# A change to a kernel

A Trainium2 kernel in Tile. Each change is traced through the code before it is run; then its result is given, and at the end why.

## The inputs

From the reference program:

~~~python
kernel_name = 'mk_seq_preln_d1_jaxref_r4_48d2ce'
~~~

The reference program's inputs, by name, type and shape:

~~~text
L0_attn_x: float32 [4, 2048, 256]
L0_attn_ln_w: float32 [256]
L0_attn_ln_b: float32 [256]
L0_attn_W_in: float32 [256, 1024]
L0_attn_conv_w: float32 [512, 1, 4]
L0_attn_conv_b: float32 [512]
L0_attn_W_xproj: float32 [512, 144]
L0_attn_W_dt: float32 [16, 512]
L0_attn_b_dt: float32 [512]
L0_attn_A_log: float32 [512, 64]
L0_attn_D: float32 [512]
L0_attn_W_out: float32 [512, 256]
L0_ffn_w_gate: int32 [768, 256]
L0_ffn_w_up: int32 [768, 256]
L0_ffn_w_down: int32 [256, 768]
~~~

## The kernel

This version passes the check below. Parts that the changes do not touch are left out, as marked.

~~~python
import numpy as np
from collections import deque
from contextlib import ExitStack
import concourse.bass as bass
import concourse.tile as tile
import concourse.bacc as _bacc
from concourse import mybir
from concourse.bass_utils import run_bass_kernel_spmd
from concourse.masks import make_identity
from concourse._compat import with_exitstack
F32 = mybir.dt.float32
BF16 = mybir.dt.bfloat16
I32 = mybir.dt.int32
AF = mybir.ActivationFunctionType
ALU = mybir.AluOpType
PSUM = bass.MemoryType.PSUM
DRAM = bass.MemoryType.DRAM
P = 128
T = 512
DM = 256
DI = 512
NS = 64
HID = 768
EPS = 1e-5
NRING = 3
NA = 4
NPS = 4
EXP_LN = "natural_log_exp_and_others"
LAT = {"PE": 195, "ACT": 137, "DVE": 150, "POOL": 150, "SP": 0, ("ACT", "PE"): 190, ("DVE", "DVE"): 130}
SLOPE = 17.0
LEAD = 170.0
LAG = -230.0
C_PACE = 1.25
CIN = 4
AHEAD = 3000.0
TICK = 10240 / 3
WARM = 3060
KEEP = 5200
D_SPAN = (8, 244)
MUL_MARGIN = 0
MUL_LEAD = 330.0
W_STEP = 8
E_SPAN = (140, 200)
SPARE = {}
HOLD = 300.0
HOLD_TOL = 300.0
HOLD_ON = ("PE", "ACT")
WINDOW = 0
WIRE = 300.0
SCAN = 1130
TINY = 160
def lag(src, dst):
    return LAT.get((src, dst), 0.0 if src == dst else LAT[src])
class Buf:
    __slots__ = ("tag", "left", "t", "slot", "turn", "view")
    def __init__(self, tag, turn, view):
        self.tag, self.turn, self.view = tag, turn, view
        self.left, self.t, self.slot = 0, None, None
class Part(tuple):
    def __new__(cls, b, i, view):
        p = super().__new__(cls, (b, i))
        p.view = view
        return p
    @property
    def t(self):
        return self.view(self[0].t.rearrange("p a t -> p (a t)"))
class Op:
    __slots__ = ("eng", "cost", "fn", "step", "bufs", "wait", "succ", "est", "end", "idx", "kind", "key", "then", "cols")
class Planner:
    def __init__(self, phys, ordered, alias):
        self.phys, self.alias = phys, alias
        self.free = {k: [(0.0, None, i) for i in range(len(v))] for k, v in phys.items()}
        self.turns, self.next, self.taken = {}, {}, set()
        self.ordered = ordered
        self.writer, self.readers = {}, {}
        self.ops = []
        self.kind = "S"
    def buf(self, tag):
        tag, view = self.alias.get(tag, (tag, None))
        t = tag if tag in self.ordered else tag + self.kind
        b = Buf(tag, self.turns.get(t, 0), view)
        self.turns[t] = b.turn + 1
        return b
    def op(self, eng, cost, fn, r=(), w=(), alloc=(), step=0.0, after=(), cols=0):
        o = Op()
        o.cols = cols
        o.eng, o.cost, o.fn, o.step, o.kind = eng, cost, fn, step, self.kind
        o.succ, o.est, o.end, o.idx, o.key = [], 0.0, None, len(self.ops), None
        deps = set()
        bufs = []
        for k in tuple(r) + tuple(w) + tuple(alloc):
            b = k
            while isinstance(b, tuple):
                b = b[0]
            if isinstance(b, Buf) and b not in bufs:
                bufs.append(b)
                b.left += 1
        o.bufs = bufs
        for k in r:
            if k in self.writer:
                deps.add(self.writer[k])
        for k in w:
            if k in self.writer:
                deps.add(self.writer[k])
            deps.update(self.readers.get(k, ()))
        for k in r:
            self.readers.setdefault(k, []).append(o)
        for k in w:
            self.writer[k] = o
            self.readers[k] = []
        deps.discard(o)
        o.then = []
        o.wait = len(deps) + len(after)
        for d in after:
            d.then.append(o)
        for d in deps:
            d.succ.append(o)
        self.ops.append(o)
        return o
    def allocatable(self, o, kind_limit):
        t = 0.0
        for b in o.bufs:
            if b.t is not None:
                continue
            f = self.free[b.tag]
            if b.tag in self.ordered:
                d = b.turn - self.next.get(b.tag, 0)
                if not f or d and (d > WINDOW or len(f) <= SPARE.get(b.tag, 9)):
                    return None
            elif o.kind == "C":
                if not f:
                    return None
            elif len(f) < kind_limit or self.next.get(b.tag, 0) != b.turn:
                return None
            t = max(t, min(x[0] + (lag(x[1], o.eng) if x[1] else 0.0) for x in f))
        return t
    def commit(self, o, start, end):
        for b in o.bufs:
            if b.t is None:
                f = self.free[b.tag]
                f.sort(key=lambda x: x[0])
                b.slot = f.pop(0)[2]
                b.t = self.phys[b.tag][b.slot]
                if b.view:
                    b.t = b.view(b.t)
                if b.tag in self.ordered or o.kind == "D":
                    self.taken.add((b.tag, b.turn))
                    n = self.next.get(b.tag, 0)
                    while (b.tag, n) in self.taken:
# ... lines 150 to 156 left out
        for s in o.succ:
            s.est = max(s.est, end + lag(o.eng, s.eng))
            s.wait -= 1
            if not s.wait:
                self.ready[s.eng].append(s)
        for s in o.then:
            s.est = max(s.est, start)
            s.wait -= 1
            if not s.wait:
                self.ready[s.eng].append(s)
    def run(self, mul):
        clock = {e: 0.0 for e in ("PE", "ACT", "DVE", "POOL", "SP")}
        busy = dict(clock)
        wire = 0.0
        cols, recent = {}, deque()
        cur = 0
        self.ready = {e: [] for e in list(clock) + ["MUL"]}
        for o in self.ops:
            if not o.wait:
                self.ready[o.eng].append(o)
        left = len(self.ops)
        def bias(o):
            if o.kind == "S":
                return 0.0
            return max(LAG, min(LEAD, SLOPE * (o.step - cur)))
        while left:
            best = None
            for e, now in clock.items():
                pick = None
                cands = []
                due = 1e18
                for o in self.ready[e]:
                    t = self.allocatable(o, 2)
                    if t is None:
                        continue
                    t = max(now, o.est, t)
                    if e == "SP" and o.kind == "S":
                        t = max(t, wire - AHEAD)
                    if o.kind == "S":
                        due = min(due, t)
                    cands.append((o, t))
                for o, t in cands:
                    late = HOLD if e in HOLD_ON and o.kind != "S" and t + o.cost > due + HOLD_TOL else 0.0
                    sc = (t + bias(o) + late, o.idx)
                    if pick is None or sc < pick[0]:
                        pick = (sc, t, [o])
                if self.ready["MUL"] and (e == "POOL" or e == "DVE" and self.ready["MUL"][0].key[0] < 4):
                    m = min(self.ready["MUL"], key=lambda o: o.idx)
                    if e == "POOL":
                        ms = sorted(
                            (o for o in self.ready["MUL"] if o.key[0] == m.key[0]), key=lambda o: o.idx
                        )
                        sc = 0.0
                    else:
                        ms = [m]
                        sc = max(LAG, min(MUL_LEAD, SLOPE * (m.step - MUL_MARGIN - cur)))
                    t = max(now, max(o.est for o in ms))
                    sc = (t + sc, m.idx)
                    if pick is None or sc < pick[0]:
                        pick = (sc, t, ms)
                if pick and (best is None or pick[1] < best[1]):
                    best = (e, pick[1], pick[2])
            assert best, "no instruction can be placed"
            e, t, os = best
            if os[0].eng == "MUL":
                cost = 450 + 1012 * len(os) if e == "POOL" else 690
                mul(e, os)
                clock[e] = end = t + cost
                busy[e] += cost
                for o in os:
                    self.ready["MUL"].remove(o)
                    o.eng = e
                    self.commit(o, t, end)
                left -= len(os)
                continue
            o = os[0]
            self.ready[e].remove(o)
            cost, times = o.cost, 1
            if e == "PE":
                i = int(t / TICK)
                if cols.get(i - 1, 0) < WARM:
                    cost *= 2
                n = o.cols or o.cost * 2.4
                while recent and recent[0][0] < t - TICK:
                    recent.popleft()
                if o.key == "decay" and sum(c for _, c in recent) < KEEP:
                    times = 2
                    cost *= 2
                    n *= 2
                recent.append((t + cost, n))
                i = int((t + cost) / TICK)
                cols[i] = cols.get(i, 0) + n
            if e == "SP":
                clock[e] = t + 625
                wire = max(wire, t + 1275) + o.cost
                end = wire + 985
                busy[e] += o.cost
            else:
                clock[e] = end = t + cost
                busy[e] += cost
            if o.key == "scan":
                cur += 1
            self.commit(o, t, end)
# ... lines 260 to 289 left out
):
    nc = tc.nc
    B, L, _ = x.shape
    NQ = L // T
    ctx.enter_context(tc.manual_schedule())
    cp = ctx.enter_context(tc.tile_pool(name="cp", bufs=1))
    pp = ctx.enter_context(tc.tile_pool(name="pp", bufs=1, space=PSUM))
    dr = ctx.enter_context(tc.tile_pool(name="dr", bufs=1, space=DRAM))
    def tiles(tag, n, shape, dt=F32, pool=cp):
        return [pool.tile(shape, dt, tag="%s%d" % (tag, i), name="%s%d" % (tag, i)) for i in range(n)]
    phys = {
        "ring": tiles("ring", NRING, [P, 16, T]),
        "stk": tiles("stk", 2, [P, T], BF16),
        "w8": tiles("w8", 1, [P, 4, T]),
        "w4": tiles("w4", 4, [P, 2, T]),
        "w2": tiles("w2", 4, [P, T]),
        "pk": tiles("pk", 1, [P, 2, T], BF16),
        "xi": tiles("xi", 2, [P, T + 3]),
        "b2": tiles("b2", 2, [P, T]),
        "yl": tiles("yl", 2, [P, T]),
        "mm": tiles("mm", 1, [P, 8, 16, 8]),
# ... lines 311 to 315 left out
        "ps": tiles("ps", NPS, [P, T], F32, pp),
    }
    pl = Planner(phys, set(phys) - {"ps"}, {})
    op, buf = pl.op, pl.buf
    nc.scalar.preload_act_table_set(EXP_LN)
    def const(tag, shape, dt=F32):
        return cp.tile(shape, dt, tag=tag, name=tag)
    ident = const("ident", [P, P])
    make_identity(nc, ident)
    negi = const("negi", [P, P], BF16)
    nc.vector.tensor_scalar(negi, ident, -1.0, None, ALU.mult)
    zero = const("zero", [P, P], BF16)
    nc.vector.memset(zero, 0.0)
    win = const("win", [P, 2, 2 * DI])
    wxp = const("wxp", [P, 2, 3, 16])
# ... lines 331 to 346 left out
    cz = const("cz", [P, 32, 3, 16])
    carry = const("carry", [P, 256])
    ctail = const("ctail", [P, 4, 3])
    nc.gpsimd.memset(wxp.rearrange("p a b c -> p (a b c)"), 0.0)
    nc.gpsimd.memset(wdt, 0.0)
    for t in phys["stk"]:
        nc.gpsimd.memset(t, 0.0)
    nc.gpsimd.memset(cz.rearrange("p a b c -> p (a b c)"), 0.0)
    def dve(n=T, ptr=False, fast=False):
        return 140 + n * (0.52 if fast else 1.0417) + (61 if ptr else 0)
    def act(n=T, psum=False, ptr=0):
        return n * 0.834 + (70 if psum else 110) + 93 * ptr
    def load(dst, src, nbytes, r=(), w=(), **k):
        return op("SP", nbytes / WIRE, lambda: nc.sync.dma_start(dst(), src), r, w, **k)
    def store(dst, src, nbytes, r=(), w=(), **k):
        return op("SP", nbytes / WIRE, lambda: nc.sync.dma_start(dst, src()), r, w, **k)
    def tok(t):
        return t.t.rearrange("p a t -> p (a t)").rearrange("p (s c) -> p s c", s=4)
    def halves(t):
        return [(t, 0), (t, 1)]
    def job(pieces, reads, ev, alloc=()):
        ps = buf("ps")
        for i, (cost, f) in enumerate(pieces):
            op("PE", cost, lambda f=f: f(ps.t), reads, [ps], alloc=alloc if i == 0 else ())
        ev(ps)
    def framed(t, b):
        return t[:, b // 2, b % 2 : b % 2 + 2, :].rearrange("p a c -> p (a c)")
    def layer_norm(src, blocks=range(4), twice=False):
# ... lines 375 to 377 left out
        def sq():
            return lp.t[:, 16 : 16 + m * nb]
        def col(b):
            return b.t[:, 0 : m * nb]
        def mv():
            return lp.t[:, 0 : 2 * nb].rearrange("p (s c) -> p s c", c=2)
        def two(v):
            return v.rearrange("p (m s) -> p m s", m=m)
        def stats(j, s):
            st = buf("bst")
            op("DVE", 402, lambda: nc.vector.bn_stats(st.t, tok(src)[:, s, :]), [(src, s // 2)], [st])
            op("DVE", TINY, lambda: nc.vector.bn_aggr(mv()[:, j, :], st.t), [st], [(lp, 0, j)])
        for j, s in enumerate(blocks):
            stats(j, s)
        mk = [(lp, 0, j) for j in range(nb)]
        def var(i):
            op(
                "ACT", 180,
                lambda: nc.scalar.activation(
                    ve.t[:, i * nb : (i + 1) * nb], mv()[:, :, 1], AF.Copy,
                    bias=EPS * EPS if i else EPS, scale=1.0 + EPS if i else 1.0,
                ),
                mk, [(ve, i)],
            )
# ... lines 402 to 407 left out
        op(
            "DVE", TINY,
            lambda: nc.vector.scalar_tensor_tensor(sq(), sq(), -0.5, col(ve), ALU.mult, ALU.mult),
            [(lp, 1)] + vk, [(lp, 1)],
        )
        op(
            "DVE", TINY,
            lambda: nc.vector.scalar_tensor_tensor(col(rs), sq(), 1.5, col(rs), ALU.add, ALU.mult),
            [(lp, 1), rs], [rs],
        )
        op(
            "DVE", TINY,
            lambda: nc.vector.scalar_tensor_tensor(
                two(nm.t[:, 0 : m * nb]), mv()[:, None, :, 0].to_broadcast([P, m, nb]), -1.0,
# ... lines 422 to 425 left out
        return rs, nm
    def normalise(dst, src, sc, blocks=range(4), o=0, ro=None):
        rs, nm = sc
        o -= blocks[0]
        ro = o if ro is None else ro
        def one(s):
            op(
                "ACT", act(DM, ptr=2),
                lambda: nc.scalar.activation(
                    tok(dst)[:, s, :], tok(src)[:, s, :], AF.Identity,
                    bias=nm.t[:, o + s : o + s + 1], scale=rs.t[:, ro + s : ro + s + 1],
                ),
                [(src, s // 2), rs, nm], [(dst, s // 2)],
            )
        for s in blocks:
            one(s)
    def transposes(src, c, ev, blocks=range(4)):
        def one(s):
            return (
                110,
                lambda ps: nc.tensor.transpose(
                    ps[:, (s - blocks[0]) * P : (s - blocks[0] + 1) * P], tok(src)[:, s, c * P : (c + 1) * P], ident
                ),
            )
        job([one(s) for s in blocks], [(src, h) for h in sorted({s // 2 for s in blocks})], ev)
    def project(w, o, xT, ev, wk_=(), alloc=()):
        def one(c):
            return (
                860,
                lambda ps: nc.tensor.matmul(
                    ps, w[:, c, o : o + P], xT.t[:, c, :], start=(c == 0), stop=(c == 1)
                ),
            )
        job([one(c) for c in range(2)], [(xT, 0), (xT, 1)] + list(wk_), ev, alloc)
    R = 3
    rsum = [dr.tile([P, 4, DM], F32, tag="rsum%d" % i, name="rsum%d" % i) for i in range(R)]
    szd = [dr.tile([P, 4, T], F32, tag="szd%d" % i, name="szd%d" % i) for i in range(R)]
    qd = [dr.tile([P, 4, T], F32, tag="qd%d" % i, name="qd%d" % i) for i in range(R)]
    bcs = [dr.tile([P, T], F32, tag="bcs%d" % i, name="bcs%d" % i) for i in range(R)]
    dusc = [
        [dr.tile([2, P, T], F32, tag="dusc%d_%d" % (i, h), name="dusc%d_%d" % (i, h)) for h in range(2)]
        for i in range(R)
    ]
    dsc = [
        [dr.tile([P, 3, 2, T], BF16, tag="dsc%d_%d" % (i, h), name="dsc%d_%d" % (i, h)) for h in range(2)]
        for i in range(R)
    ]
    def part(b, i, n):
        return Part(b, i, lambda f: f[:, i * DM : i * DM + n])
# ... lines 475 to 504 left out
    def sel_cast(h, st):
        op(
            "DVE", dve(fast=True),
            lambda: nc.vector.tensor_copy(selb.rearrange("k p m -> k (p m)")[:, h * T : (h + 1) * T], st.t),
            [st], [("selb", h)],
        )
    def decay_rates(al):
        al2 = buf("w2")
        op(
            "DVE", dve(256, fast=True),
            lambda: nc.vector.tensor_copy(
                al2.t[:, 0:256].rearrange("p (j n d) -> p j d n", d=2, j=2),
                al.t[:, 0:256].rearrange("p (d j n) -> p j d n", d=2, j=2),
# ... lines 518 to 520 left out
        def one(j):
            return (
                110,
                lambda ps: nc.tensor.transpose(ps[:, j * P : (j + 1) * P], al2.t[:, j * P : (j + 1) * P], ident),
            )
        def ev(ps):
            op("ACT", act(256, True), lambda: nc.scalar.activation(a2f, ps.t[:, 0:256], AF.Exp), [ps], ["a2"])
        job([one(j) for j in range(2)], [al2], ev)
        op("DVE", dve(256, fast=True), lambda: nc.vector.tensor_scalar(a2f, a2f, -1.0, None, ALU.mult), ["a2"], ["a2"])
    def ffn_weights():
        raw = [part(stage, i, DM) for i in range(18)]
        def fetch(m, h):
            i = m * 6 + h * 3
            if m < 2:
                src = (w_gate, w_up)[m][h * 3 * P : (h + 1) * 3 * P, :].rearrange("(k p) n -> p k n", p=P)
            else:
                src = w_down[h * P : (h + 1) * P, :].rearrange("p (k n) -> p k n", k=3)
            dst = part(stage, i, 3 * DM)
            load(
                lambda: dst.t.bitcast(I32).rearrange("p (k n) -> p k n", k=3), src, 393216, w=raw[i : i + 3]
            )
        def one(i):
# ... lines 543 to 545 left out
            else:
                dst = wd[:, (k % 3) * 2 : (k % 3) * 2 + 2, (k // 3) * P : (k // 3 + 1) * P]
            key = raw[i]
            op(
                "DVE", dve(DM, fast=True),
                lambda: nc.vector.tensor_scalar(key.t, key.t.bitcast(I32), 1.0 / 127.0, None, ALU.mult),
                [key], [key],
            )
            def tr(c):
                return (
                    110,
                    lambda ps: nc.tensor.transpose(
                        ps[:, c * P : (c + 1) * P], key.t[:, c * P : (c + 1) * P], ident
                    ),
                )
            def ev(ps):
                op(
                    "ACT", act(DM, True),
                    lambda: nc.scalar.copy(dst, ps.t[:, 0:256].rearrange("p (c m) -> p c m", c=2)),
                    [ps], [("wgu", m, k) if m < 2 else ("wd", k // 3, k % 3)],
                )
            job([tr(0), tr(1)], [key], ev)
        for m in range(3):
            for h in range(2):
# ... lines 570 to 574 left out
    def load_x(n):
        b, q = n // NQ, n % NQ
        xt = buf("w4")
        xv = x[b, q * T : (q + 1) * T, :].rearrange("(s p) c -> p s c", p=P)
        if n == 0:
            for h in range(2):
                load(lambda h=h: tok(xt)[:, 2 * h : 2 * h + 2, :], xv[:, 2 * h : 2 * h + 2, :], 262144, w=[(xt, h)])
        else:
            load(lambda: tok(xt), xv, 524288, w=halves(xt))
        return xt
    def front(n):
# ... lines 586 to 588 left out
        rp = buf("s4")
        op("ACT", 180, lambda: nc.scalar.activation(rp.t[:, 0:4], rs.t[:, 0:4], AF.Copy, bias=1.0), [rs], [rp])
        xn = buf("w4")
        normalise(xn, xt, (rs, nm), o=4)
# ... lines 593 to 595 left out
        def ev_t(c):
            def ev(ps):
                op(
                    "ACT", act(T, True, 2),
                    lambda: nc.scalar.activation(
                        xnT.t[:, c, :], ps.t, AF.Identity, bias=lnb[:, c : c + 1], scale=lnw[:, c : c + 1]
                    ),
                    [ps, "lnw", "lnb"], [(xnT, c)],
                )
            return ev
# ... lines 606 to 608 left out
    def front_a(n):
# ... lines 610 to 612 left out
        def ev_x(k):
            def ev(ps):
                xi = buf("xi")
                if q == 0:
                    op("DVE", 60, lambda: nc.vector.memset(xi.t[:, 0:3], 0.0), [], [(xi, 0)])
                else:
                    op("ACT", 180, lambda: nc.scalar.copy(xi.t[:, 0:3], ctail[:, k, :]), [("ctail", k)], [(xi, 0)])
                op("ACT", act(T, True), lambda: nc.scalar.copy(xi.t[:, 3 : T + 3], ps.t), [ps], [(xi, 1)])
                if q < NQ - 1:
                    op("ACT", 180, lambda: nc.scalar.copy(ctail[:, k, :], ps.t[:, T - 3 : T]), [ps], [("ctail", k)])
                op(
                    "ACT", act(T, True, 2),
                    lambda: nc.scalar.activation(
                        ps.t, ps.t, AF.Identity, bias=cb[:, k : k + 1], scale=cw[:, k, 3:4]
                    ),
                    [ps, "cw", "cb"], [ps],
                )
                def tap(j):
                    op(
                        "DVE", dve(T, True),
                        lambda: nc.vector.scalar_tensor_tensor(
                            u.t[:, k, :] if j == 2 else ps.t, xi.t[:, j : j + T], cw[:, k, j : j + 1], ps.t,
                            ALU.mult, ALU.add,
                        ),
                        [(xi, 0), (xi, 1), ps], [(u, k)] if j == 2 else [ps],
                    )
                for j in range(3):
                    tap(j)
# ... lines 641 to 645 left out
    def project_z(n):
        xnT = rest[n][0]
        szs = gates[n] = [buf("w4"), buf("w4")]
        def ev_z(k):
            def ev(ps):
                op(
                    "ACT", act(T, True), lambda: nc.scalar.copy(szs[k // 2].t[:, k % 2, :], ps.t),
                    [ps], [(szs[k // 2], k % 2)],
                )
            return ev
        for k in range(4):
            project(win, DI + k * P, xnT, ev_z(k), ["win"])
    def mix(n):
        r = n % R
        u = rest[n][1]
        uk = [(u, k) for k in range(4)]
        b2 = B2[n] = buf("b2")
        def mm_bc(k):
            return (
                860,
                lambda ps: nc.tensor.matmul(ps, wbc[:, k, :], u.t[:, k, :], start=(k == 0), stop=(k == 3)),
            )
        def ev_bc(ps):
            ct = buf("w2") if n else part(stage, 18, T)
            op("ACT", act(T, True), lambda: nc.scalar.copy(ct.t, ps.t), [ps], [ct])
            store(bcs[r], lambda: ct.t, 262144, [ct], [("bcs", r)])
            load(
                lambda: b2.t, bcs[r][0:64, None, :].to_broadcast([64, 2, T]), 262144,
                r=[("bcs", r)], w=[b2],
            )
        job([mm_bc(k) for k in range(4)], uk + ["wbc"], ev_bc)
    def softplus(n, m):
        r, q, k = n % R, n % NQ, (0, 2, 1, 3)[m]
        u, dtr = rest[n][1:]
        h, i = m // 2, m % 2
        if q and i == 0:
            heads_in[n, h] = buf("x0")
        if n == 0 and m == 1:
            e, rl, w = (part(stage, 26 + 2 * j, T) for j in range(3))
            pk = Part(stage, 22, lambda f: f[:, 22 * DM : 24 * DM].bitcast(BF16).rearrange("p (j t) -> p j t", j=2))
        else:
            e, w, rl, pk = buf("w2"), buf("w2"), buf("w2"), buf("pk")
        def lo():
            return rl.t.bitcast(BF16)[:, 0:T]
        def ev(ps):
            op("ACT", act(T, True), lambda: nc.scalar.activation(e.t, ps.t, AF.Abs), [ps], [e])
            op("ACT", act(), lambda: nc.scalar.activation(e.t, e.t, AF.Exp, scale=-1.0), [e], [e])
            op("ACT", act(), lambda: nc.scalar.activation(w.t, e.t, AF.Copy, bias=1.0), [e], [w])
            op("ACT", act(), lambda: nc.scalar.activation(rl.t, w.t, AF.Copy, bias=-1.0), [w], [rl])
            op("ACT", act(), lambda: nc.scalar.activation(w.t, w.t, AF.Ln), [w], [w])
            op(
                "DVE", dve(),
                lambda: nc.vector.scalar_tensor_tensor(ps.t, ps.t, 0.0, w.t, ALU.max, ALU.add), [ps, w], [ps],
            )
            op("DVE", dve(), lambda: nc.vector.tensor_tensor(ps.t, ps.t, rl.t, ALU.subtract), [ps, rl], [ps])
            op("DVE", dve(), lambda: nc.vector.tensor_tensor(ps.t, ps.t, e.t, ALU.add), [ps, e], [ps])
            op("ACT", act(T, True), lambda: nc.scalar.copy(pk.t[:, 0, :], ps.t), [ps], [(pk, 0)])
            op("DVE", dve(), lambda: nc.vector.tensor_tensor(w.t, ps.t, u.t[:, k, :], ALU.mult), [ps, (u, k)], [w])
            store(dusc[r][h][i], lambda: w.t, 262144, [w], [("dusc", r, h, i)])
            if q:
                x0 = heads_in[n, h]
                op("ACT", 180, lambda: nc.scalar.copy(x0.t[:, 0, :, i], ps.t[:, 0:1].to_broadcast([P, 64])), [ps], [(x0, 0, i)])
                op("ACT", 180, lambda: nc.scalar.copy(x0.t[:, 1, :, i], w.t[:, 0:1].to_broadcast([P, 64])), [w], [(x0, 1, i)])
            def less(j):
                op(
                    "PE", 216,
                    lambda: nc.tensor.matmul(
                        ps.t, negi, pk.t[:, j, :], start=False, stop=True, skip_group_check=True
                    ),
                    [(pk, j), "negi"], [ps],
                )
            less(0)
            op("ACT", act(T, True), lambda: nc.scalar.copy(pk.t[:, 1, :], ps.t), [ps], [(pk, 1)])
            less(1)
            op("ACT", act(T, True), lambda: nc.scalar.copy(lo(), ps.t), [ps], [rl])
        job(
            [(860, lambda ps: nc.tensor.matmul(ps, wdt[:, k * P : (k + 1) * P], dtr.t[:, 0:T], start=True, stop=True))],
            [dtr, "wdt"], ev, [e],
        )
        store(
            dsc[r][h][:, 0:2, i, :], lambda: pk.t, 262144, [(pk, 0), (pk, 1)],
            [("dsc", r, h, i)],
        )
        store(dsc[r][h][:, 2, i, :], lo, 131072, [rl], [("dsl", r, h, i)])
    def front_b(n):
        b, q, r = n // NQ, n % NQ, n % R
        xnT, u = rest[n]
        uk = [(u, k) for k in range(4)]
        if n:
            project_z(n)
            szs = gates[n]
            zk = [(z, k) for z in szs for k in range(2)]
            def silu():
                nc.scalar.activation(u.t, u.t, AF.Silu)
                for h in range(2):
                    nc.scalar.activation(szs[h].t, szs[h].t, AF.Silu)
                nc.scalar.preload_act_table_set(EXP_LN)
            op("ACT", 6240, silu, uk + zk, uk + zk)
        else:
            def silu_a():
                nc.scalar.activation(u.t[:, 0:3, :], u.t[:, 0:3, :], AF.Silu)
            def silu_b():
                nc.scalar.activation(u.t[:, 3, :], u.t[:, 3, :], AF.Silu)
                nc.scalar.preload_act_table_set(EXP_LN)
# ... lines 750 to 752 left out
        def mm_dt(k):
            return (
                240,
                lambda ps: nc.tensor.matmul(
                    ps[32 * k : 32 * k + 32, :], framed(wxp, k), u.t[:, k, :], start=True, stop=True
                ),
            )
        def ev_dt(ps):
            op(
                "ACT", act(T, True, 1),
                lambda: nc.scalar.activation(dtr.t[:, 0:T], ps.t, AF.Identity, bias=dm[:, 2:3]), [ps, "dm"], [dtr],
            )
        job([mm_dt(k) for k in range(4)], uk + ["wxp"], ev_dt)
# ... lines 766 to 783 left out
            def silu():
                for h in range(2):
                    nc.scalar.activation(szs[h].t, szs[h].t, AF.Silu)
                nc.scalar.preload_act_table_set(EXP_LN)
# ... lines 788 to 793 left out
    def gate_y(n, y2, hf, rh, ld):
        r = n % R
        def fetch(w):
            src = (szd, qd)[w][r]
            load(
                lambda: ld[w].t.rearrange("p (d t) -> p d t", d=2),
                src.rearrange("p (d h) t -> p d h t", d=2)[:, :, hf, rh * 256 : (rh + 1) * 256],
                262144, r=[(("szd", "qd")[w], r, hf), (("szd", "qd")[w], r, hf + 2)],
                w=halves(ld[w]) if w else [ld[w]],
            )
# ... lines 804 to 807 left out
        ps = buf("ps")
        def mm(j):
            op(
                "PE", 220,
                lambda: nc.tensor.matmul(
                    ps.t[:, j * P : (j + 1) * P], yt.t[:, rh * 4 + j, :], prm, start=False, stop=(j == 3),
                    skip_group_check=True,
                ),
                [(yt, k) for k in range(8)] + ["prm"], [ps],
            )
        def skip(d):
            k = d * 2 + hf
            def f():
                v = ld[1].t[:, d * 256 : (d + 1) * 256].rearrange("p (r t) -> p r t", r=4)
                y = ps.t.rearrange("p (r d t) -> p d r t", r=4, d=2)[:, d]
                nc.scalar.activation(y, v, AF.Copy, scale=dd[:, k : k + 1])
            op("ACT", act(256, False, 1), f, [ps, (ld[1], d), "dd"], [ps])
        open_bank(ps)
        for d in range(2):
# ... lines 827 to 829 left out
        op(
            "DVE", dve(),
            lambda: nc.vector.tensor_tensor(
                y2.t.rearrange("p (d h) (x r t) -> p d h x r t", d=2, x=2, r=4)[:, :, hf, rh],
                ps.t.rearrange("p (r d t) -> p d r t", r=4, d=2),
                ld[0].t.rearrange("p (d r t) -> p d r t", d=2, r=4),
                ALU.mult,
            ),
            [ps, ld[0]], [(y2, hf, rh)],
        )
    def open_bank(ps):
        op(
            "PE", 216,
            lambda: nc.tensor.matmul(ps.t, zero, zero[:, 0:1].to_broadcast([P, T]), start=True, stop=True),
            ["zero"], [ps],
        )
    def mm_tok(w, src, s, k, ks):
        return (
            430,
            lambda ps: nc.tensor.matmul(
                ps[:, (s % 2) * DM : (s % 2 + 1) * DM],
                src(k)[:, s * P : (s + 1) * P],
                w[:, k, :],
                start=(k == ks[0]),
                stop=(k == ks[-1]),
            ),
        )
    def mm_tok_add(w, src, s, k, ks):
        return (
            430,
            lambda ps: nc.tensor.matmul(
                ps[:, (s % 2) * DM : (s % 2 + 1) * DM],
                src(k)[:, s * P : (s + 1) * P],
                w[:, k, :],
                start=False,
                stop=(k == ks[-1]),
                skip_group_check=True,
            ),
        )
    def residual(pieces, reads, x1, h):
        ps = buf("ps")
        v = lambda: tok(x1)[:, h * 2 : h * 2 + 2, :].rearrange("p s c -> p (s c)")
        open_bank(ps)
        op("ACT", act(), lambda: nc.scalar.copy(ps.t, v()), [(x1, h), ps], [ps])
        for cost, f in pieces:
            op("PE", cost, lambda f=f: f(ps.t), reads, [ps])
        op("ACT", act(T, True), lambda: nc.scalar.copy(v(), ps.t), [ps], [(x1, h)])
    def ev_add(x1, h):
        def ev(ps):
            op(
                "DVE", dve(),
                lambda: nc.vector.tensor_tensor(
                    tok(x1)[:, h * 2 : h * 2 + 2, :],
                    tok(x1)[:, h * 2 : h * 2 + 2, :],
                    ps.t.rearrange("p (s c) -> p s c", s=2),
                    ALU.add,
                ),
                [ps, (x1, h)], [(x1, h)],
            )
        return ev
    def back(n):
        r = n % R
        b, q = n // NQ, n % NQ
        y2 = buf("w8")
        for hf in range(2):
            for rh in range(2):
                ld = [buf(("yl", "w2")[rh]) for _ in range(2)]
                for _ in gate_y(n, y2, hf, rh, ld):
                    pass
        x1 = buf("w4")
        load(lambda: tok(x1), rsum[r], 524288, r=[("rsum", r)], w=[(x1, 0), (x1, 1)])
        for h in range(2):
            yk = [(y2, hf, h) for hf in range(2)]
            residual(
                [mm_tok_add(wout, lambda k: y2.t[:, k, :], s, k, range(4)) for s in (2 * h, 2 * h + 1) for k in range(4)],
                yk + ["wout"], x1, h,
            )
        store(rsum[r], lambda: tok(x1), 524288, halves(x1), [("rsum", r)])
    def back_b(n):
        r = n % R
        b, q = n // NQ, n % NQ
        x1 = buf("w4")
        load(lambda: tok(x1), rsum[r], 524288, r=[("rsum", r)], w=halves(x1))
        sc = layer_norm(x1)
        xn = buf("w4")
        normalise(xn, x1, sc)
        xT = buf("w4")
        def ev_t(c):
            def ev(ps):
                op("ACT", act(T, True), lambda: nc.scalar.copy(xT.t[:, c, :], ps.t), [ps], [(xT, c)])
            return ev
        for c in range(2):
            transposes(xn, c, ev_t(c))
        hma, hmb = buf("w8"), buf("w4")
        def hm(k):
            return hma.t[:, k, :] if k < 4 else hmb.t[:, k - 4, :]
        hk = [(hma, k) for k in range(4)] + [(hmb, k) for k in range(2)]
        def ev_g(k):
            def ev(ps):
                op("ACT", act(T, True), lambda: nc.scalar.copy(hm(k), ps.t), [ps], [hk[k]])
            return ev
        def ev_u(k):
            def ev(ps):
                op(
                    "DVE", dve(), lambda: nc.vector.tensor_tensor(hm(k), hm(k), ps.t, ALU.mult),
                    [ps, hk[k]], [hk[k]],
                )
            return ev
        for k in range(6):
            project(wgu, k * P, xT, ev_g(k), [("wgu", 0, k)])
        def silu():
            nc.scalar.activation(hma.t, hma.t, AF.Silu)
            nc.scalar.activation(hmb.t, hmb.t, AF.Silu)
            nc.scalar.preload_act_table_set(EXP_LN)
        op("ACT", 5300, silu, hk, hk)
        for k in range(6):
            project(wgu, HID + k * P, xT, ev_u(k), [("wgu", 1, k)])
        wdk = [("wd", c, k) for c in range(2) for k in range(3)]
        for h in range(2):
            residual(
                [mm_tok_add(wd, hm, s, k, range(6)) for s in (2 * h, 2 * h + 1) for k in range(6)],
                hk + wdk, x1, h,
            )
        store(
            out[b, q * T : (q + 1) * T, :].rearrange("(s p) c -> p s c", p=P), lambda: tok(x1), 524288,
            [(x1, 0), (x1, 1)], [],
        )
    def project_out(y2, x1, h, hf):
        ks = (hf, hf + 2)
        job(
            [mm_tok(wout, lambda k: y2.t[:, k, :], s, k, ks) for s in (2 * h, 2 * h + 1) for k in ks],
            [(y2, hf, h), "wout"], ev_add(x1, h),
        )
    last = {}
    def back_early(n):
        y2, x1 = buf("w8"), buf("w4")
        load(lambda: tok(x1), rsum[n % R], 524288, r=[("rsum", n % R)], w=halves(x1))
        gs = [
            gate_y(n, y2, hf, rh, [buf(t), buf(t)])
            for hf in range(2)
            for rh, t in enumerate(("yl", "w2"))
        ]
        for rh in range(2):
            next(gs[rh])
        for rh in range(2):
            for _ in gs[rh]:
                pass
        for h in range(2):
# ... lines 978 to 981 left out
    def back_last(n):
# ... lines 983 to 992 left out
        def norm(h):
            normalise(xn, x1, layer_norm(x1, bl[h]), bl[h])
        def ev_t(c, h):
            def ev(ps):
                op(
                    "ACT", act(256, True), lambda: nc.scalar.copy(xT.t[:, c, half[h]], ps.t[:, 0:256]),
                    [ps], [(xT, c, h)],
                )
            return ev
        def hm(k):
            return hma.t[:, k, :] if k < 4 else hmb.t[:, k - 4, :]
        def hk(k, h):
            return (hma if k < 4 else hmb, k, h)
        def ev_g(k, h):
            def ev(ps):
                op(
                    "ACT", act(256, True), lambda: nc.scalar.copy(hm(k)[:, half[h]], ps.t[:, 0:256]),
                    [ps], [hk(k, h)],
                )
            return ev
        def ev_u(k, h):
            def ev(ps):
                v = hm(k)[:, half[h]]
                nc.vector.tensor_tensor(v, v, ps.t[:, 0:256], ALU.mult)
            return lambda ps: op("DVE", dve(256), lambda: ev(ps), [ps, hk(k, h)], [hk(k, h)])
        def project_half(o, h, ev, wk_):
            def one(c):
                return (
                    430,
                    lambda ps: nc.tensor.matmul(
                        ps[:, 0:256], wgu[:, c, o : o + P], xT.t[:, c, half[h]], start=(c == 0), stop=(c == 1)
                    ),
                )
            job([one(c) for c in range(2)], [(xT, 0, h), (xT, 1, h), wk_], ev)
        def silu(h):
            ks = [hk(k, h) for k in range(6)]
            def f():
                for t in (hma, hmb):
                    nc.scalar.activation(t.t[:, :, half[h]], t.t[:, :, half[h]], AF.Silu)
            op("ACT", 1550 + 1283 * (h == 0), f, ks, ks)
        norm(0)
        norm(1)
        def turn(h):
            for c in range(2):
                transposes(xn, c, ev_t(c, h), bl[h])
# ... lines 1038 to 1052 left out
        for h in range(2):
            job(
                [mm_tok(wd, hm, s, k, range(6)) for s in bl[h] for k in range(6)],
                [hk(k, h) for k in range(6)] + wdk, ev_add(x1, h),
            )
            ov = out[b, q * T : (q + 1) * T, :].rearrange("(s p) c -> p s c", p=P)[:, 2 * h : 2 * h + 2, :]
            store(ov, lambda h=h: tok(x1)[:, 2 * h : 2 * h + 2, :], 262144, [(x1, h)], [])
    def fill_c(n):
        c2 = buf("yl")
        at = n * 256 + 12
        load(
            lambda: c2.t, bcs[n % R][64:128, None, :].to_broadcast([64, 2, T]), 262144,
            r=[("bcs", n % R)], w=[c2], step=at,
        )
        def one(d):
            op(
                "ACT", act(T, False, 1),
                lambda: nc.scalar.activation(
                    cz[:, :, 0::2, :].rearrange("p k i (t d) -> p k i t d", d=2)[:, :, :, :, d],
                    c2.t.rearrange("p (k i t) -> p k i t", i=2, t=8),
                    AF.Identity, scale=dm[:, d : d + 1],
                ),
                [c2, "dm"], [("cz", d)], step=at,
            )
        for d in range(2):
            one(d)
    def carry_over(n, h):
        x0, ps = heads_in[n, h], buf("ps")
        b2 = B2[n]
        sl = slice(h * P, (h + 1) * P)
        at = n * 256 + (10 if h else -40)
        ck = [("carry", h * 8 + i) for i in range(8)]
        xk = [(x0, j, i) for j in range(2) for i in range(2)]
        def spread(j):
            op(
                "PE", 110,
                lambda: nc.tensor.transpose(
                    ps.t[:, j * P : (j + 1) * P], x0.t[:, j].rearrange("p n d -> p (n d)"), ident
                ),
                xk, [ps], step=at,
            )
        for j in range(2):
            spread(j)
        ck2 = carry[:, sl]
        def c0(j):
            return x0.t[:, j].rearrange("p n d -> p (n d)")
        op(
            "DVE", dve(P), lambda: nc.vector.tensor_tensor(ps.t[:, 0:P], ps.t[:, 0:P], a2f[:, sl], ALU.mult),
            [ps, "a2"], [ps], step=at,
        )
        op(
            "ACT", act(P, True, 1),
            lambda: nc.scalar.activation(c0(1), ps.t[:, P : 2 * P], AF.Copy, scale=b2.t[:, 0:1]),
            [ps, b2], xk[2:4], step=at,
        )
        op(
            "ACT", act(P, True), lambda: nc.scalar.activation(c0(0), ps.t[:, 0:P], AF.Exp),
            [ps], xk[0:2], step=at,
        )
        op(
            "POOL", 460, lambda: nc.gpsimd.tensor_tensor(ck2, ck2, c0(0), ALU.mult),
            xk[0:2] + ck, ck, step=at,
        )
        op(
            "POOL", 460, lambda: nc.gpsimd.tensor_tensor(ck2, ck2, c0(1), ALU.add),
            xk[2:4] + ck, ck, step=at,
        )
    def group(G):
        n, g = G // 16, G % 16
        r, h, row = n % R, g // 8, (g % 8) * 16
        b2 = B2[n]
        first = n % NQ == 0
        pl.kind = "S"
        stk = buf("stk")
        stl = load(
            lambda: stk.t[0:96, :], dsc[r][h][row : row + 16].rearrange("p j d t -> (p j d) t"), 98304,
            r=[(d, r, h, i) for d in ("dsc", "dsl") for i in range(2)], w=[stk],
        )
        ring = buf("ring")
        keys = [(ring, k) for k in range(16)]
        heads = [(ring, k, 0) for k in range(0, 16, 4)]
        def load_du(a, m):
            src = dusc[r][h][:, row + a : row + a + m, :].rearrange("d p t -> d (p t)")
            o = load(
                lambda: ring.t[:, a : a + m, :].rearrange("p a t -> p (a t)"),
                src[None, :, :].to_broadcast([64, 2, m * T]),
                m * 262144,
                r=[("dusc", r, h, 0), ("dusc", r, h, 1)],
                w=keys[a : a + m] + heads[a // 4 : (a + m + 3) // 4],
                after=[stl] if G == 0 and a == 4 else [last["du"]] if "du" in last else [],
            )
            last["du"] = o
        def mul(p):
            o = op("MUL", 0, None, [b2, keys[p]], [keys[p]], step=G * 16 + p)
            o.key = (G * 4 + p // 4, ring, p, b2, 0 if first else 1)
        for c in range(4):
            for a, m in ((0, 1), (1, 1), (2, 2)) if G == 0 and c == 0 else ((4 * c, 4),):
                load_du(a, m)
            for p in range(4):
                mul(c * 4 + p)
        if not first:
            op(
                "POOL", 250,
                lambda: nc.gpsimd.tensor_copy(ring.t[:, :, 0], carry[:, g * 16 : g * 16 + 16]),
                [("carry", g), keys[3]], heads,
            )
        def pair(p):
            idx = g * 16 + p
            a = buf("a")
            o = op(
                "PE", 216, lambda: nc.tensor.matmul(a.t, selb[:, p, :], stk.t, start=True, stop=True),
                [stk, ("selb", p // 4)], [a], cols=512,
            )
            o.key = "decay"
            op(
                "ACT", 576,
                lambda: nc.scalar.activation(a.t, a.t, AF.Exp, scale=a2f[:, idx : idx + 1]), [a, "a2"], [a],
            )
            def scan():
                v = ring.t[:, p, :]
                nc.vector.tensor_tensor_scan(v, a.t, v, 0.0, ALU.mult, ALU.add)
            o = op("DVE", SCAN, scan, [a, keys[p], heads[p // 4]], [keys[p]])
            o.key = "scan"
        for p in range(16):
            pair(p)
        if (n + 1) % NQ:
            op(
                "ACT", 240,
                lambda: nc.scalar.copy(carry[:, g * 16 : g * 16 + 16], ring.t[:, :, T - 1]),
                keys, [("carry", g)],
            )
        pl.kind = "C"
        s0 = (G + 1) * 16
        mm = buf("mm")
        czk = [("cz", d) for d in range(2)]
        def unit(pm, r8):
            def f():
                for k in range(8):
                    cg, i = k % 4, k // 4
                    blk = r8 * 8 + cg * 2 + i
                    nc.tensor.matmul(
                        pm.t[cg * 32 : cg * 32 + 32, (r8 % 4) * P : (r8 % 4 + 1) * P],
                        framed(cz, blk),
                        ring.t[:, :, blk * 8 : blk * 8 + 8],
                        start=(i == 0),
                        stop=(i == 1),
                    )
            return f
        for hb in range(2):
            pm = buf("ps")
            for j in range(4):
                r8 = hb * 4 + j
                op(
                    "PE", 592, unit(pm, r8), keys + czk, [pm], step=s0 + 1 + C_PACE * r8,
                    after=[last["ext"]] if "ext" in last else [], cols=1024,
                )
            def evac(hb=hb, pm=pm):
                nc.scalar.copy(
                    mm.t[:, hb * 4 : hb * 4 + 4].rearrange("p r a t -> p (r a t)"), pm.t
                )
            op("ACT", act(T, True), evac, [pm], [(mm, hb)], step=s0 + 5 * C_PACE * (1 + hb))
        if g % 8 == 0:
            yts[n, h] = buf("yt")
        yt = yts[n, h]
        ex = buf("ps")
        def ext():
            for jl in range(2):
                for jh in range(4):
                    nc.tensor.matmul(
                        ex.t[jh * 32 : jh * 32 + 32, 0:P],
                        framed(exs, jh * 2 + jl),
                        mm.t[:, :, :, jh * 2 + jl],
                        start=(jl == 0),
                        stop=(jl == 1),
                    )
        last["ext"] = op("PE", 592, ext, [(mm, 0), (mm, 1), "exs"], [ex], alloc=[yt], step=s0 + 18, cols=1024)
        def put():
            nc.scalar.copy(
                yt.t[:, :, (g % 8) * 16 : (g % 8) * 16 + 16],
                ex.t[:, 0:P].rearrange("p (r a) -> p r a", r=8),
            )
        op("ACT", 160, put, [ex], [(yt, g % 8)], step=s0 + 20)
        if g == 15 and n + 1 < NT:
            fill_c(n + 1)
    def dense(parts, n, span=D_SPAN):
        pl.kind = "D"
        a = len(pl.ops)
        for f, arg in parts:
            f(*arg)
        os = pl.ops[a:]
        tot = sum(o.cost for o in os)
        t, lo, hi = 0.0, n * 256 + span[0], n * 256 + span[1]
        for o in os:
            o.step = lo + (hi - lo) * t / tot if n >= 0 else -1000
            t += o.cost
    def mul(eng, os):
        _, ring, p, b2, t0 = os[0].key
        m = len(os)
        v = ring.t[:, p : p + m, t0:]
        e = nc.gpsimd if eng == "POOL" else nc.vector
        e.tensor_tensor(v, v, b2.t[:, None, t0:].to_broadcast([P, m, T - t0]), ALU.mult)
    NT = B * NQ
    stage = buf("ring")
    pl.kind = "D"
    x0 = load_x(0)
# ... lines 1258 to 1268 left out
    for n in range(NT):
# ... lines 1270 to 1285 left out
        for g in range(16):
            if n == NT - 1 and g == 8:
                dense([(back_early, (n,))], n, E_SPAN)
            group(n * 16 + g)
            if g % 8 == 7 and (n + 1) % NQ:
                pl.kind = "C"
                carry_over(n + 1, g // 8)
    dense([(back_last, (NT - 1,))], NT)
    pl.run(mul)
def kernel(
    L0_attn_x, L0_attn_ln_w, L0_attn_ln_b, L0_attn_W_in, L0_attn_conv_w, L0_attn_conv_b,
    L0_attn_W_xproj, L0_attn_W_dt, L0_attn_b_dt, L0_attn_A_log, L0_attn_D, L0_attn_W_out,
    L0_ffn_w_gate, L0_ffn_w_up, L0_ffn_w_down,
):
# ... lines 1300 to 1308 left out
    for i, a in enumerate(arrays):
        name = "in%d" % i
        aps.append(
            nc.dram_tensor(name, a.shape, mybir.dt.from_np(a.dtype), kind="ExternalInput").ap()
        )
        ins[name] = a
    o = nc.dram_tensor("out", L0_attn_x.shape, F32, kind="ExternalOutput").ap()
# ... lines 1316 to 1320 left out
~~~

## The check

Each version is built for the chip and then run in the instruction-level simulator with its race detector on. The run must end, and the outputs must be finite and agree with the reference within bounds. A version can fail by a data race, a semaphore race, a deadlock, NaN or inf, wrong values, a read of memory that it has not written, or a refusal by the build. The simulator fills memory that was never written with NaN and refuses most reads of bytes that still belong to an earlier tile. Tile gives a tile its slot at its first write; tiles of one tag take their slots in the order in which the code first writes them, while other ready work may be reordered; a deadlock over slots is found when the kernel is built.

## Change 1, to the kernel above

~~~diff
--- before.py
+++ after.py
@@ -42,6 +42,7 @@
 W_STEP = 8
 E_SPAN = (140, 200)
 SPARE = {}
+MUL_SET = 8
 HOLD = 300.0
 HOLD_TOL = 300.0
 HOLD_ON = ("PE", "ACT")
@@ -200,8 +201,9 @@
                     sc = (t + bias(o) + late, o.idx)
                     if pick is None or sc < pick[0]:
                         pick = (sc, t, [o])
-                if self.ready["MUL"] and (e == "POOL" or e == "DVE" and self.ready["MUL"][0].key[0] < 4):
+                if self.ready["MUL"] and (e == "POOL" or e == "DVE" and self.ready["MUL"][0].key[0][0] == 0):
                     m = min(self.ready["MUL"], key=lambda o: o.idx)
+                    whole = m.key[0][0] == 0 or MUL_SET == sum(o.key[0] == m.key[0] for o in self.ready["MUL"])
                     if e == "POOL":
                         ms = sorted(
                             (o for o in self.ready["MUL"] if o.key[0] == m.key[0]), key=lambda o: o.idx
@@ -212,7 +214,7 @@
                         sc = max(LAG, min(MUL_LEAD, SLOPE * (m.step - MUL_MARGIN - cur)))
                     t = max(now, max(o.est for o in ms))
                     sc = (t + sc, m.idx)
-                    if pick is None or sc < pick[0]:
+                    if whole and (pick is None or sc < pick[0]):
                         pick = (sc, t, ms)
                 if pick and (best is None or pick[1] < best[1]):
                     best = (e, pick[1], pick[2])
@@ -693,12 +695,12 @@
             op("ACT", act(), lambda: nc.scalar.activation(w.t, e.t, AF.Copy, bias=1.0), [e], [w])
             op("ACT", act(), lambda: nc.scalar.activation(rl.t, w.t, AF.Copy, bias=-1.0), [w], [rl])
             op("ACT", act(), lambda: nc.scalar.activation(w.t, w.t, AF.Ln), [w], [w])
+            op("POOL", 1462, lambda: nc.gpsimd.tensor_tensor(rl.t, rl.t, e.t, ALU.subtract), [rl, e], [rl])
             op(
                 "DVE", dve(),
                 lambda: nc.vector.scalar_tensor_tensor(ps.t, ps.t, 0.0, w.t, ALU.max, ALU.add), [ps, w], [ps],
             )
             op("DVE", dve(), lambda: nc.vector.tensor_tensor(ps.t, ps.t, rl.t, ALU.subtract), [ps, rl], [ps])
-            op("DVE", dve(), lambda: nc.vector.tensor_tensor(ps.t, ps.t, e.t, ALU.add), [ps, e], [ps])
             op("ACT", act(T, True), lambda: nc.scalar.copy(pk.t[:, 0, :], ps.t), [ps], [(pk, 0)])
             op("DVE", dve(), lambda: nc.vector.tensor_tensor(w.t, ps.t, u.t[:, k, :], ALU.mult), [ps, (u, k)], [w])
             store(dusc[r][h][i], lambda: w.t, 262144, [w], [("dusc", r, h, i)])
@@ -930,9 +932,11 @@
             return ev
         def ev_u(k):
             def ev(ps):
+                up = buf("w2")
+                op("ACT", act(T, True), lambda: nc.scalar.copy(up.t, ps.t), [ps], [up])
                 op(
-                    "DVE", dve(), lambda: nc.vector.tensor_tensor(hm(k), hm(k), ps.t, ALU.mult),
-                    [ps, hk[k]], [hk[k]],
+                    "POOL", 1462, lambda: nc.gpsimd.tensor_tensor(hm(k), hm(k), up.t, ALU.mult),
+                    [up, hk[k]], [hk[k]],
                 )
             return ev
         for k in range(6):
@@ -1144,18 +1148,18 @@
             last["du"] = o
         def mul(p):
             o = op("MUL", 0, None, [b2, keys[p]], [keys[p]], step=G * 16 + p)
-            o.key = (G * 4 + p // 4, ring, p, b2, 0 if first else 1)
+            o.key = ((G, p // MUL_SET), ring, p, b2, 0 if first else 1)
         for c in range(4):
             for a, m in ((0, 1), (1, 1), (2, 2)) if G == 0 and c == 0 else ((4 * c, 4),):
                 load_du(a, m)
-            for p in range(4):
-                mul(c * 4 + p)
         if not first:
             op(
                 "POOL", 250,
                 lambda: nc.gpsimd.tensor_copy(ring.t[:, :, 0], carry[:, g * 16 : g * 16 + 16]),
-                [("carry", g), keys[3]], heads,
-            )
+                [("carry", g)], heads,
+            )
+        for p in range(16):
+            mul(p)
         def pair(p):
             idx = g * 16 + p
             a = buf("a")
~~~

### Trace

1. The hunks in order.
 - `MUL_SET = 8` is added, a planner constant.
 - `run`: the DVE test becomes `key[0][0] == 0`. A flag `whole` gates the choice of a multiply set.
 - `softplus`: `rl -= e` is added on POOL, and the DVE add of `e` into `ps` is removed. Tags w2 and ps.
 - `back_b`, `ev_u`: a new w2 buffer `up`, an ACT copy from PSUM, and the product moved from DVE to POOL.
 - `group`: keys become `(G, p // 8)`; the carry copy drops its read of `keys[3]` and is created before the 16 multiplies, which now follow all the loads. Ring columns 0 and 1: are touched.

2. Key types. `o.key` of a multiply is now `((G, s), ring, p, b2, t0)`. `mul` unpacks `_, ring, p, b2, t0 = os[0].key`, still five items. The old test `key[0] < 4` meant sets 0 to 3, which is G = 0; `key[0][0] == 0` is the same. For DVE, if the first ready entry has G = 0, the minimum idx `m` has G = 0 too, so `whole` is true. The other printed tests on `o.key` compare it with strings, which a tuple survives, or compare `o.key[0]` with `m.key[0]`, both now tuples.

3. Does `ring.t[:, p : p + m, t0:]` cover exactly the chosen multiplies? For G > 0, `whole` needs eight ready entries of the set: p = 0..7 or 8..15, so m = 8 and the slices are 0:8 and 8:16. The span is contiguous. After the first set is removed, the second is the minimum and is counted afresh.

4. G = 0 accepts partial sets, and its set now joins p = 0..3 with 4..7. Loads come as a = 0, 1, 2 (m = 2), 4, 8, 12. The load at a = 4 is held by `after=[stl]`, not by the a = 2 load. Could p = 4..7 be ready while 2 and 3 are not, making a POOL pick of {0, 1, 4..7} cover 0:6? Loads a = 0 and a = 4 need the same two `dusc` stores, and a = 4 additionally waits for `stl`. Hence a = 0 becomes ready no later and with no later `est`. Loads 1 and 2 are released at the start of the one before, so their time is `now` or the shared store end. All are SP, kind S, with bias 0 and the same `wire - AHEAD` term; ties go to the smaller idx. So whenever a = 4 is a candidate, the next of 0, 1, 2 is one too and wins. Ready entries form a prefix; DVE removes the smallest one, POOL all of the set. What remains is contiguous.

5. Can `whole` stall the planner at "no instruction can be placed"? For G = 5, the first set needs loads a = 0 and a = 4. Both use the one ring buffer, placed by the first load; the second waits only for the first's start through `last["du"]` and for the same `dusc` keys. Neither load waits for a multiply of its own ring. `b2` is common to the set. The load chain makes the minimum set fill before later ones. Ring reuse waits on earlier groups, already in turn order. At the final group the same two loads fill each set. No cycle comes out of this.

6. The carry copy. It was after multiply 3 by `keys[3]`; now it is created first. What guards `ring.t[:, :, 0]`? It writes `heads`, one key per four rows; each load of four writes `heads[a // 4 : (a + 7) // 4]`, one entry. The copy therefore follows all four loads. It exists only if `not first`, where t0 = 1: multiplies touch columns 1..511, disjoint from column 0, and all such multiplies run on POOL. Each scan reads `heads[p // 4]` and `keys[p]`, so it follows both copy and multiply. The ACT save of column T - 1 into `carry` writes `("carry", g)` after the copy read it. The removed order protected no shared byte.

7. The Trainium skill's GPSIMD page warns that consecutive Pool instructions are no barrier between Q7 cores when one reads partitions another core wrote. The added POOL operations are elementwise with identical partitions on inputs and output, so each core meets its own 16 partitions. Cross-engine waits come from the framework's tile access tracking.

8. The softplus arithmetic. Before: `ps = max(ps,0) + ln w`, then `- rl`, then `+ e`. Now rl becomes `rl - e` and ps loses it: `- (rl - e)`. The sign agrees. `rl = w - 1` is written by ACT before the POOL operation, and `e` holds the second Exp. Only w is overwritten by Ln. The later `lo()` write into rl has the DVE subtract as a reader to follow, so the correction is consumed first.

9. Its operands: `rl` and `e` are w2 tiles, `[P, T]` F32 in SBUF, or parts 28 and 26 of `stage` when n = 0, m = 1. Widths are 512 elements at 7168 and 6656, disjoint. `Part` is a tuple and keys hash as before. GpSimd sees no PSUM. The in-place output equals its input range.

10. `ev_u`: ACT copies the full `ps` (512 fp32) to `up`, then POOL computes `hm(k) * up`. Both operands are SBUF; `ps` is read only by ACT, meeting the skill's rule that GpSimd cannot touch PSUM. `hk[k]` is read and written, so Silu, which writes `hk`, precedes it, and the down projection reads all `hk` afterwards. The whole of `up` is written first.

11. Do six extra w2 turns per `back_b` deadlock four slots? Try Silu late: ups 0..3 fill w2, and up to three D ps banks hold further results, since D needs two of four free. Silu needs only the gate copies, whose ps turns came earlier and which need no w2. Silu runs, POOL multiplies release ups 0..3, and 4 and 5 follow. Earlier w2 turns, such as a softplus triple, are allocated e, w, rl in creation order and end at their own stores, needing no later w2. Later turns wait on ups whose only users stand beside them. Lines 1270-1285, with the dense order, are left out, but those printed dependencies point backwards in creation order.

12. Does moving work to POOL break reuse or lag lookups? `lag` takes `LAT["POOL"] = 150`, or 0 for POOL to POOL. Cost 1462 equals 450 + 1012. A reused physical tile is the same object, so tracked reads by POOL hold back its next writer. No tile is added, so space is unchanged. Part of `commit` is left out and is not judged.

13. Weighing: no failing line appears. The riskiest new access is the G = 0 slice built from a partial eight-set, closed by the shared `dusc` requirement with the idx tie-break; next is the early column-0 copy, closed by `heads` and `t0 = 1`. The remaining risk lies in plan changes passing through unseen lines. The forecast is a pass.

Verdict before the run: it passes the check (chance of passing: 87 in 100).

### Result

The version passed the check.

## Why change 1 passed

A near version was refused by the build:

~~~text
ValueError: I-338: Engine Pool is invalid for TensorScalarPtr instruction. Must be DVE. A scalar_tensor_tensor runs only on the Vector engine (DVE), and the compiler refuses the program. Use nc.vector.scalar_tensor_tensor
  line 1323, in kernel: mamba_ffn_kernel(tc, *aps, o)
  line 1300, in mamba_ffn_kernel: pl.run(mul)
  line 263, in run: o.fn()
  line 698, in <lambda>: lambda: nc.gpsimd.scalar_tensor_tensor(rl.t, w.t, -1.0, e.t, ALU.add, ALU.subtract), [w, e], [rl],
~~~

From that version to this one:

~~~diff
--- before.py
+++ after.py
@@ -694,9 +694,7 @@
             op("ACT", act(), lambda: nc.scalar.activation(e.t, e.t, AF.Exp, scale=-1.0), [e], [e])
             op("ACT", act(), lambda: nc.scalar.activation(w.t, e.t, AF.Copy, bias=1.0), [e], [w])
-            op(
-                "POOL", 1462,
-                lambda: nc.gpsimd.scalar_tensor_tensor(rl.t, w.t, -1.0, e.t, ALU.add, ALU.subtract), [w, e], [rl],
-            )
+            op("ACT", act(), lambda: nc.scalar.activation(rl.t, w.t, AF.Copy, bias=-1.0), [w], [rl])
             op("ACT", act(), lambda: nc.scalar.activation(w.t, w.t, AF.Ln), [w], [w])
+            op("POOL", 1462, lambda: nc.gpsimd.tensor_tensor(rl.t, rl.t, e.t, ALU.subtract), [rl, e], [rl])
             op(
                 "DVE", dve(),
~~~

The easiest place to break was moving part of the softplus correction to Pool. The near version did this with `nc.gpsimd.scalar_tensor_tensor(rl.t, w.t, -1.0, e.t, ALU.add, ALU.subtract)`, and the build refused it: "Engine Pool is invalid for TensorScalarPtr instruction. Must be DVE." That rule comes from the message.

The passing version splits the work. ACT forms `w - 1` with `AF.Copy, bias=-1.0`, and Pool runs only the two-tensor form, `nc.gpsimd.tensor_tensor(rl.t, rl.t, e.t, ALU.subtract)`. The kernel already issues this form on Pool in `carry_over` and in the planner's `mul`. Both operands are 512-wide F32 SBUF tiles, so the skill's bar on GpSimd touching PSUM is met. `ev_u` meets it as well, by copying `ps` into `up` first.

The arithmetic is kept: the old `- rl`, `+ e` becomes `- (rl - e)`. The `rl` copy reads `w` before `Ln` overwrites it.

The multiply regrouping holds for G above 0 because `whole` demands eight ready entries. For G = 0 partial sets are accepted, and only the pass shows that the plan built here chose sound slices. The early carry copy holds because its `heads` keys follow the loads, while those multiplies start at column 1.

On a chip. No chip run of this version is shown, and a pass in the simulator leaves that open.

The trace in hindsight. The forecast was right. Steps 3, 5 and 6 closed their planner risks, and steps 8 to 10 closed the operands moved to Pool.

Step 4 is false where it says that loads 1 and 2 are "released at the start of the one before". The loads at a = 0, 1 and 2 all write `heads[0]`, so each also depends on the end of the one before, and its `est` is that end. The load at a = 4 writes `heads[1]` and waits only for the `dusc` stores and the start of `stl`, so it can have the smaller time and be placed first. The printed code therefore does not prove that ready entries form a prefix, and step 13, which calls this risk closed by the `dusc` requirement and the tie-break, rests on the same argument. The pass settles it only for the plan built here.

Step 8 says that `e` holds "the second Exp", but `softplus` has one Exp, which is the second activation on `e`; its conclusion is not affected. Steps 9 and 10 tested memory, shape and aliasing, but not whether Pool accepts the opcode, which is the rule the near version broke; the pass settles that for `tensor_tensor` with subtract.

Step 11 is false where it says the softplus triple must "end at their own stores": `w` and `rl` are stored, but `e` has no store and its last user is now the Pool subtract. Its conclusion stands.

Steps 11 and 12 left the dense order and part of `commit` open as unprinted lines. The pass settles both doubts for the plan built here.

To carry over. When arithmetic is moved from the Vector engine to Pool, check that Pool accepts that exact instruction form, besides checking that no operand lies in PSUM: here the two-tensor form built and `scalar_tensor_tensor` was refused.
